# A change to a kernel

A Trainium2 kernel in raw Bass. Each change is traced through the code before it is run; then its result is given, and at the end why.

## The inputs

The reference program's inputs, by name, type and shape:

~~~text
x: float32 [625, 512]
src: int32 [20000]
dst: int32 [20000]
edge_type_3: int32 [20000]
node_type_3: int32 [625]
L0_gnn_W_rel: float32 [3, 512, 512]
L0_gnn_b_rel: float32 [3, 512]
L0_gnn_W_self: float32 [3, 512, 512]
L0_gnn_b_self: float32 [3, 512]
L0_ffn_ln_g: float32 [512]
L0_ffn_ln_b: float32 [512]
L0_ffn_wg_group: float32 [512, 4]
L0_ffn_wg_inner: float32 [4, 512, 8]
L0_ffn_W1: float32 [4, 8, 512, 64]
L0_ffn_b1: float32 [4, 8, 64]
L0_ffn_W2: float32 [4, 8, 64, 512]
L0_ffn_b2: float32 [4, 8, 512]
L0_ffn_gln_g: float32 [4, 512]
L0_ffn_gln_b: float32 [4, 512]
L1_gnn_W1l: float32 [512, 512]
L1_gnn_b1l: float32 [512]
L1_gnn_W1r: float32 [512, 512]
L1_gnn_W2l: float32 [512, 512]
L1_gnn_b2l: float32 [512]
L1_gnn_W2r: float32 [512, 512]
L1_gnn_ln1_w: float32 [512]
L1_gnn_ln1_b: float32 [512]
L1_gnn_ln2_w: float32 [512]
L1_gnn_ln2_b: float32 [512]
L1_ffn_ln_g: float32 [512]
L1_ffn_ln_b: float32 [512]
L1_ffn_w_r: float32 [8, 512]
L1_ffn_b_r: float32 [8]
L1_ffn_W1: float32 [8, 512, 2048]
L1_ffn_b1: float32 [8, 2048]
L1_ffn_W2: float32 [8, 2048, 512]
L1_ffn_b2: float32 [8, 512]
~~~

## The kernel

This version passes the check below. Parts that the changes do not touch are left out, as marked.

~~~python
from contextlib import ExitStack
import numpy as np
import concourse.bass as bass
from concourse import mybir
F32 = mybir.dt.float32
F32R = mybir.dt.float32r
F16 = mybir.dt.float16
I32 = mybir.dt.int32
U32 = mybir.dt.uint32
U16 = mybir.dt.uint16
ALU = mybir.AluOpType
ACT = mybir.ActivationFunctionType
AX = mybir.AxisListType
N = 625
D = 512
NT, TP = 5, 125
NP2 = N + 1
HALF = [(0, 314), (314, 312)]
KD = D // 128
E = 20000
ET = E // TP
UNR = 4
EG = ET // UNR
NR = 3
CW = NR * TP
SUB = [(0, 63), (63, 62)]
NS = NT * len(SUB)
FLAGS = [(0, 3), (3, 6), (6, 9), (9, 10)]
G0, E0 = 4, 8
NX = 8
DH = 2048
SLOTS = 256
NI = 12
# ... lines 34 to 36 left out
HU = 1024
STATIC = 36
# ... lines 39 to 58 stand in the diff
    if k < 6:
        return "work", WORK["SELF"] + 5 * (k - 2)
# ... lines 61 to 65 left out
def gnn_moe(nc, x_in, ids_in, ntype_in, rows_in, wstat, wmoe, gate_in, b1_0, b2_0, glnb_in,
            rb_in, b1_1, b2_1, out):
    with ExitStack() as ctx:
# ... lines 69 to 71 left out
        def sem(name):
            if name not in sems:
                sems[name] = ctx.enter_context(nc.semaphore(name))
            return sems[name]
        X = sb("X", [TP, NT, D])
        U = sb("U", [128, NT, D])
        Z = sb("Z", [128, NT, D])
        HB = sb("HB", [128, NT, D])
        rows = sb("rows", [TP, 6, D])
        raw = sb("raw", [128, RING, HU])
        wsp = sb("wsp", [128, RING, 2, HU], F32R)
        XT = sb("XT", [128, 2, KD, NP2], F32R)
# ... lines 84 to 89 left out
        ident = sb("ident", [128, 128])
        tri = sb("tri", [TP, TP], F16)
        ones = sb("ones", [128, 128], F32R)
# ... lines 93 to 98 left out
        mv = sb("mv", [TP, NT, 2])
        std = sb("std", [TP, NT])
        rs = sb("rs", [TP, NT])
# ... lines 102 to 106 left out
        p12 = sb("p12", [TP, NT, 5, 2])
# ... lines 108 to 120 left out
        gsl = sb("gsl", [TP, NT, 4])
        gcur = sb("gcur", [TP, NT, 2])
# ... lines 123 to 132 left out
        Y = big(TP, 0, 2, NR * NT, D)
# ... lines 134 to 144 left out
        XS = big(TP, 0, 2, NT, D)
        AT = big(TP, 2 * NT * D, 2, NT, NP2)
# ... lines 147 to 150 left out
        S = big(TP, o, NT, SLOTS)
# ... lines 152 to 154 left out
        ST = big(128, o, 2, N)
        o += 2 * N
        YS = big(128, o, 2, 2, D)
        assert o + 4 * D <= BIGW
        zf, uf, hf = flat(Z), flat(U), flat(HB)
# ... lines 160 to 171 left out
        gT = uf[0:8, 1256:1256 + NP2]
        bT = uf[0:8, 1882:1882 + D]
        i8 = hf[0:TP, 2000:2200].bitcast(U32).rearrange("p (a b n) -> p a b n", a=NT, b=5)
# ... lines 175 to 181 stand in the diff
        marked = uf[0:1, 0:800].rearrange("p (a c n) -> p a c n", a=2, c=NS)
        present = uf[0:1, 1024:1424].rearrange("p (c n) -> p c n", c=NS)
# ... lines 184 to 187 left out
        gsv = hf[0:TP, 1130:1170].rearrange("p (a n) -> p a n", a=NT)
        gw_raw = hf[:, 600:776].rearrange("p (a n) -> p a n", a=KD)
        mk = hf[:, 800:928]
# ... lines 191 to 195 left out
        s1 = hf[0:TP, 1250:1250 + NT * SLOTS].rearrange("p (a n) -> p a n", a=NT)
        hid = zf[:, 0:1024].rearrange("p (b c s) -> p b c s", b=2, c=2)
# ... lines 198 to 209 stand in the diff
        ln_std, ln_mom, ln_out = sem("ln_std"), sem("ln_moments"), sem("ln_out")
        xt_hi, y_hi, y_lo = sem("xt_hi"), sem("y_hi"), sem("y_lo")
        oh_ready, oh_used = sem("onehot_ready"), sem("onehot_used")
        ac_hi, ag_hi, ag_lo = sem("ac_hi"), sem("ag_hi"), sem("ag_lo")
        ex_in, ex_out = sem("exp_in"), sem("exp_out")
        gates_ready, gt_hi = sem("gates_ready"), sem("gates_t_hi")
        relu_done, f2_done, ht_hi, ht_lo = sem("relu_done"), sem("gated"), sem("ht_hi"), sem("ht_lo")
        xs_src, xs_hi, xs_lo = sem("xs_source"), sem("xs_hi"), sem("xs_lo")
# ... lines 218 to 227 stand in the diff
                                                  sem("ys_hi"), sem("ys_lo"))
        sc_full, sc_added = sem("scattered"), sem("scatter_added")
        out_done = sem("out_landed")
# ... lines 231 to 255 stand in the diff
            sp.wait_ge(out_done, 16)
        @block.gpsimd
        def _(pool):
            def io(o_, pattern, mul):
                pool.iota(o_, pattern, base=0, channel_multiplier=mul,
                          allow_small_or_imprecise_dtypes=True).then_inc(iotas, 1)
# ... lines 262 to 270 left out
            def lo(slot):
                pool.tensor_tensor(wsp[:, slot, 1, :], raw[:, slot, :],
                                   wsp[:, slot, 0, :].bitcast(F32), ALU.subtract).then_inc(weight_lo, 1)
            for n in range(STATIC):
                pool.wait_ge(weight_hi, n + 1)
                lo(n % RING)
            pool.wait_ge(rows_free, 4)
            io(siota, [[1, SLOTS]], 0)
            pool.wait_ge(items_ready, 1)
# ... lines 280 to 287 stand in the diff
                for r in range(n):
                    act.dma_start(rows[:, dst0 + r, :],
                                  rows_in[src0 + r:src0 + r + 1, :].partition_broadcast(TP)
                                  .rearrange("p a n -> p (a n)")).then_inc(sem_, 16)
            act.dma_start(gw_raw, gate_in).then_inc(small_in, 16)
            act.dma_start(nti[:, :], ntype_in).then_inc(small_in, 16)
            act.dma_start(b1c[:, :], b1_0).then_inc(small_in, 16)
# ... lines 295 to 298 left out
            def copy(dst, src, sem_):
                act.activation(dst, src, ACT.Copy).then_inc(sem_, 1)
            def hi_unit(k):
                if k >= STATIC // 2:
                    return
                for n in (2 * k, 2 * k + 1):
                    act.wait_ge(raw_in[n % RING], 16 * (n // RING + 1))
                    if k >= 2:
                        kind, v = unit_end(k - 2)
                        act.wait_ge(work_full if kind == "work" else acc_full, v)
                    copy(wsp[:, n % RING, 0, :], raw[:, n % RING, :], weight_hi)
            def norm(name):
                act.wait_ge(ln_mom, LN[name] + 1)
# ... lines 312 to 322 stand in the diff
                    copy(XS[:, 0, j, :], (U, U, Z)[s][0:TP, j, :], xs_hi)
# ... lines 324 to 330 left out
            def gate_exp(s):
                act.wait_ge(ex_in, s + 1)
                act.activation(ex[:, :, :], ex[:, :, :], ACT.Exp).then_inc(ex_out, 1)
# ... lines 334 to 409 left out
            norm("c2")
            norm("x3")
# ... lines 412 to 420 stand in the diff
                act.wait_ge(raw_in[k % RING], i * (16 * PER_ITEM // RING)
                            + 16 * ((STATIC + k) // RING + 1))
# ... lines 423 to 464 left out
        def _(pe):
            w = [0]
            a = [0]
            def work():
                k = w[0]
                if k >= 3:
                    pe.wait_ge(work_drained, k - 2)
                w[0] += 1
                return bank_w(k)
            def acc(j):
                if a[0] >= NT:
                    pe.wait_ge(acc_drained, a[0] - NT + 1)
                a[0] += 1
                return ps[j]
            def three(o_, terms, start, stop):
                last = None
                for n, (lh, ll, rh, rl) in enumerate(terms):
                    for m, (l, r) in enumerate([(lh, rh), (lh, rl), (ll, rh)]):
                        last = pe.matmul(o_, l, r, start=start and n == 0 and m == 0,
                                         stop=stop and n == len(terms) - 1 and m == 2)
                return last
            def weights(k):
# ... lines 487 to 501 stand in the diff
            def logits(name, c0, n):
                assert w[0] == WORK[name]
                for t0, tw in HALF:
                    three(work()[0:n, 0:tw],
                          [(gw[:, 0, kc, c0:c0 + n], gw[:, 1, kc, c0:c0 + n],
                            XT[:, 0, kc, t0:t0 + tw], XT[:, 1, kc, t0:t0 + tw])
                           for kc in range(KD)], True, True).then_inc(work_full, 1)
            def logits_back(name, src, n):
                assert w[0] == WORK[name]
                b = work()
                for j in range(NT):
                    last = pe.transpose(b[0:TP, n * j:n * j + n], src[0:n, TP * j:TP * j + TP],
                                        ident[0:n, 0:n])
# ... lines 515 to 522 stand in the diff
                for j in range(NT):
                    rows_by(work()[0:TP, :], XT, j, r).then_inc(work_full, 1)
# ... lines 525 to 543 left out
            for c in range(NT):
# ... lines 545 to 547 left out
                for h, (d0, dw) in enumerate(SUB):
# ... lines 549 to 552 left out
                    with pe.Fori(first, end) as it:
                        for u in range(UNR):
                            pe.wait_ge(oh_ready, before + it * UNR + (u + 1))
                            for j in range(NT):
                                last = pe.matmul(
# ... lines 558 to 561 left out
                            last.then_inc(oh_used, 1)
                for j in range(NT):
                    pe.matmul(ps[j][0:TP, 0:CW], zero[:, 0:TP], zero[:, 0:CW],
                              start=False, stop=True).then_inc(acc_full, 1)
# ... lines 566 to 577 stand in the diff
            logits("LI", 4, 32)
            pe.wait_ge(work_drained, WORK["LIB"])
            logits_back("LIB", logT[0], 32)
            pe.wait_ge(gates_ready, 1)
            for width, sl in ((32, None), (G0, 4)):
                for t0, t1 in PARTS:
                    b = work()
                    for j in range(t0, t1):
                        src = (gat[:, j, 0:4, :].rearrange("p a b -> p (a b)") if sl is None
                               else gat[:, j, 4, 0:G0])
                        last = pe.transpose(b[0:width, TP * (j - t0):TP * (j - t0 + 1)], src,
# ... lines 589 to 604 left out
            def second(g, k):
                weights(k)
                pe.wait_ge(ht_lo, 8 * (g + 1))
                for j in range(NT):
                    sl = slice(TP * j, TP * j + TP)
                    b = acc(j)[0:TP, :]
                    three(b, [(HT[:, g % 2, 0, cc, sl], HT[:, g % 2, 1, cc, sl], wpart(k, cc, 0),
                               wpart(k, cc, 1)) for cc in range(KD)], True, False)
                    three(b, [(IW[:, 0, sl], IW[:, 1, sl], B2[:, 0, g, :], B2[:, 1, g, :])],
                          False, True).then_inc(acc_full, 1)
            hidden(0, 6)
            hidden(1, 7)
            second(0, 8)
# ... lines 618 to 631 stand in the diff
                banks = [acc(j)[0:TP, :] for j in range(NT)]
# ... lines 633 to 635 left out
                if s == 0:
                    pe.wait_ge(at_lo, NT)
                    for c0, cw in HALF:
                        b = work()
                        for part in range(2):
                            for j in range(NT):
                                last = pe.matmul(b[:, 0:cw], ones[0:TP, :], AT[:, part, j, c0:c0 + cw],
# ... lines 643 to 652 left out
                pe.wait_ge(ag_lo, 2 * KD * (s + 1))
                for j in range(NT):
                    three(banks[j], [(AG[:, 0, kc, TP * j:TP * j + TP], AG[:, 1, kc, TP * j:TP * j + TP],
# ... lines 656 to 666 stand in the diff
            logits_back("LRB", logT[0], NX)
            pe.wait_ge(sel_ready, 1)
# ... lines 669 to 673 left out
            for j in range(NT):
                last = pe.matmul(b[:, 64:72], ones_h[:, :], sel16[:, j, :], start=j == 0, stop=j == NT - 1)
            last.then_inc(work_full, 1)
            for t0, t1 in PARTS:
                b = work()
                for j in range(t0, t1):
                    last = pe.transpose(b[0:NX, TP * (j - t0):TP * (j - t0 + 1)], gat[:, j, 0, :],
# ... lines 681 to 697 stand in the diff
                for dk in range(KD):
                    if dk >= 2:
                        pe.wait_ge(xc_lo, i * KD + (KD + dk - 1))
                    elif not isinstance(i, int):
                        pe.wait_ge(sc_added, i * NT + NT)
                    for j in range(NT):
                        for part in range(2):
                            last = pe.matmul(ps[6 + dk % 2][:, 0:SLOTS],
# ... lines 706 to 708 left out
            def scatter(i):
                pe.wait_ge(st_ready, i + 1)
                pe.wait_ge(ys_lo, i * 2 + 2)
                for j in range(NT):
                    if j >= 2:
                        pe.wait_ge(sc_added, i * NT + (j - 1))
                    for h in range(2):
                        for part in range(2):
                            last = pe.matmul(ps[6 + j % 2][0:TP, :], ST[:, h, TP * j:TP * j + TP],
                                             YS[:, part, h, :], start=h == 0 and part == 0,
                                             stop=h == 1 and part == 1)
                    last.then_inc(sc_full, 1)
# ... lines 721 to 727 stand in the diff
                        for f in range(2):
# ... lines 729 to 739 left out
                    else:
                        pe.wait_ge(hd_lo, i * 16 + (2 * q + 2))
                        for h in range(tiles):
                            hs = slice(128 * h, 128 * h + 128)
                            last = three(ps[h][:, :],
                                         [(HD[:, q % 2, 0, f, hs], HD[:, q % 2, 1, f, hs],
                                           wh[:, f, :], wl[:, f, :]) for f in range(2)], q == 0, q == 7)
                            if q == 7:
                                last.then_inc(o_full, 2 // tiles)
# ... lines 749 to 754 stand in the diff
                    item(i, 2)
# ... lines 756 to 759 left out
        def _(dve):
            steps = [0]
            def did(ins):
                ins.then_inc(step, 1)
                steps[0] += 1
            def settle():
                dve.wait_ge(step, steps[0])
            def minus(dst, src, hi, sem_=None):
                ins = dve.tensor_tensor(dst, src, hi.bitcast(F32), ALU.subtract)
                if sem_ is None:
                    did(ins)
                else:
                    ins.then_inc(sem_, 1)
            def stat(j, src):
                did(dve.bn_stats(stats[:, j, :], src[0:TP, j, :]))
            def moments(name):
                settle()
                for j in range(NT):
                    ins = dve.bn_aggr(mv[:, j, :], stats[:, j, :])
                    if j < NT - 1:
                        did(ins)
                ins.then_inc(ln_mom, 1)
                dve.wait_ge(ln_std, LN[name] + 1)
                did(dve.reciprocal(rs[:, :], std[:, :]))
                settle()
            def norm(name, src, dst, ready=0):
                for j in range(ready, NT):
                    stat(j, src)
                moments(name)
                for j in range(NT):
# ... lines 790 to 796 stand in the diff
                for j in range(NT):
                    did(dve.scalar_tensor_tensor(dst[0:TP, j, :], src[0:TP, j, :], mv[:, j, 0:1],
# ... lines 799 to 806 stand in the diff
                    dve.wait_ge(work_full, WORK[name] + q + 1)
                    dve.tensor_copy(to[:, c0:c0 + cw], bank_w(WORK[name] + q)[0:n, 0:cw]
                                    ).then_inc(work_drained, 1)
# ... lines 810 to 824 stand in the diff
                    for p in range(n):
# ... lines 826 to 843 left out
                for c, (o_, last) in enumerate(((gat, False), (eqt, True))):
# ... lines 845 to 850 left out
                    did(dve.tensor_tensor(o_[:, :, 0:n, :], o_[:, :, 0:n, :],
                                          p12[:, :, 0:n, c:c + 1].to_broadcast(shape), ALU.mult))
                settle()
# ... lines 854 to 867 stand in the diff
            did(dve.tensor_copy(etype, ids[:, 2, :]))
            dve.wait_ge(small_in, 80)
# ... lines 870 to 872 left out
            minus(gw[:, 1, :, :], gw_raw, gw[:, 0, :, :])
# ... lines 874 to 882 stand in the diff
            for t in range(1, NR):
                settle()
# ... lines 885 to 891 stand in the diff
            for n in range(NR * NT):
                k = WORK["Y"] + n
# ... lines 894 to 997 left out
            dve.nop().then_inc(rows_free, 1)
# ... lines 999 to 1007 stand in the diff
            dve.wait_ge(work_full, k + 1)
# ... lines 1009 to 1096 left out
            hidden(2)
            settle()
# ... lines 1099 to 1104 stand in the diff
                    weigh(g, j)
                settle()
                for j in range(NT):
# ... lines 1108 to 1120 stand in the diff
            transposed("T3")
            for j in range(NT):
                dve.wait_ge(xs_hi, j + 1)
# ... lines 1124 to 1138 left out
            def conv(s):
# ... lines 1140 to 1152 left out
                for j in range(NT):
                    n = ACC[("C1", "C2")[s]] + j
                    dve.wait_ge(acc_full, n + 1)
                    dve.tensor_tensor(Z[0:TP, j, :], ps[j][0:TP, :], rows[:, 3 * s, :],
                                      ALU.add).then_inc(acc_drained, 1)
# ... lines 1158 to 1167 stand in the diff
            transposed("T4")
            for j in range(NT):
                dve.wait_ge(xs_hi, NT + j + 1)
# ... lines 1171 to 1182 left out
            for j in range(NT):
                did(dve.scalar_tensor_tensor(X[:, j, :], Z[0:TP, j, :], rs[:, j:j + 1],
                                             X[:, j, :], ALU.mult, ALU.add))
            settle()
# ... lines 1187 to 1208 stand in the diff
                              rbt[:, :].unsqueeze(1).to_broadcast([TP, NT, NX]), ALU.add
# ... lines 1210 to 1217 stand in the diff
            did(dve.tensor_tensor(gsb, it, idxf[:, :, 0, 1:2].to_broadcast(shape), ALU.is_equal))
# ... lines 1219 to 1226 stand in the diff
            did(dve.tensor_scalar(cum[:, 1, :], b[:, 64:72], 0.5, None, ALU.is_gt))
            for lim in (SLOTS + 0.5, 2 * SLOTS + 0.5):
# ... lines 1229 to 1260 left out
            dve.tensor_copy(items[:, 0:NI], itf[:, :]).then_inc(items_ready, 1)
            did(dve.tensor_scalar(cbase, cbase, float(SLOTS), None, ALU.mult))
            settle()
            dve.tensor_tensor(gsv, b[0:TP, 0:40].rearrange("p (a b) -> p a b", a=NT),
# ... lines 1265 to 1303 stand in the diff
            def s_second(j):
                return dve.scalar_tensor_tensor(S[:, j, :], siota, gcur[:, j, 1:2], s1[:, j, :],
                                                ALU.is_equal, ALU.add)
            dve.wait_ge(iotas, 9)
            for j in range(NT):
                did(s_first(j))
            settle()
# ... lines 1311 to 1321 stand in the diff
                    dve.wait_ge(xc_hi, done + (dk + 1))
                    minus(XC[:, 1, dk, :], ps[6 + dk % 2][:, 0:SLOTS], XC[:, 0, dk, :], xc_lo)
            def scattered(i):
                for j in range(NT):
                    dve.wait_ge(sc_full, i * NT + (j + 1))
# ... lines 1327 to 1332 stand in the diff
                    ins.then_inc(loop, 1)
                def hidden_low(q):
                    for f in range(2):
                        n = 2 * q + f
                        dve.wait_ge(hd_hi, i * 16 + (n + 1))
# ... lines 1338 to 1347 stand in the diff
                    n += 1
# ... lines 1349 to 1352 left out
                    for c in range(2):
                        loop_did(dve.scalar_tensor_tensor(junk, R4[:, c, :], sid[:, h:h + 1],
                                                          R4[:, 2 + c, :], ALU.is_equal, ALU.mult,
                                                          accum_out=gs[:, h, c:c + 1]))
# ... lines 1357 to 1362 stand in the diff
                loop_did(dve.tensor_scalar(gcur[:, :, :], gcur[:, :, :], -float(SLOTS), None, ALU.add))
# ... lines 1364 to 1370 left out
                for j in range(NT):
# ... lines 1372 to 1377 stand in the diff
                for h in range(2):
                    dve.wait_ge(o_full, i * 2 + (h + 1))
                    dve.tensor_scalar(ysf[:, h, :], ps[h][:, :], gsum[:, h:h + 1], None,
                                      ALU.mult).then_inc(ys_done, 1)
# ... lines 1382 to 1408 left out
    rows = [a["L0_gnn_b_rel"], a["L0_gnn_b_self"], a["L0_ffn_ln_g"][None], a["L0_ffn_ln_b"][None],
            a["L0_ffn_gln_g"]]
# ... lines 1411 to 1429 left out
~~~

## The check

Each version is built for the chip and then run in the instruction-level simulator with its race detector on. The run must end, and the outputs must be finite and agree with the reference within bounds. A version can fail by a data race, a semaphore race, a deadlock, NaN or inf, wrong values, a read of memory that it has not written, or a refusal by the build. The simulator fills memory that was never written with NaN and refuses most reads of bytes that still belong to an earlier tile.

## Change 1, to the kernel above

~~~diff
--- before.py
+++ after.py
@@ -39,20 +39,27 @@
 PER_ITEM = 16
 RING = 4
 PARTS = [(0, 3), (3, 5)]
+SPAN = [(0, 313), (313, 312)]
 WORK, ACC = {}, {}
 _n = 0
-for _name, _uses in [("T0", 8), ("Y", 15), ("FLAG", 4), ("SELF", 15), ("AGG", 5), ("T1", 8), ("LG", 2), ("T2", 8),
-                     ("LGB", 1), ("LI", 2), ("LIB", 1), ("GT", 4), ("FF", 64), ("GB", 5), ("T3", 8),
-                     ("DEG", 2), ("AG1", 8), ("T4", 8), ("AG2", 8), ("T5", 8), ("LR", 2), ("LRB", 1), ("POS", 1),
-                     ("GX", 2), ("FB", 5), ("DG", 5), ("END", 0)]:
+for _name, _uses in [("T0", 5), ("Y", 15), ("FLAG", 4), ("SELF", 15), ("AGG", 5), ("T1", 5), ("LG", 2), ("T2", 5),
+                     ("LGB", 1), ("LI", 2), ("LIB", 1), ("GT", 4), ("FF", 64), ("GB", 5), ("T3", 5),
+                     ("DEG", 2), ("AG1", 8), ("T4", 5), ("AG2", 8), ("T5", 5), ("LR", 2), ("LRB", 1),
+                     ("POS", 1), ("GX", 2), ("DGT", 2), ("END", 0)]:
     WORK[_name] = _n
     _n += _uses
 _n = 0
-for _name, _uses in [("CNT", 25), ("MOE", 20), ("C1", 5), ("C2", 5), ("END", 0)]:
+for _name, _uses in [("CNT", 25), ("MOE", 20), ("C1", 5), ("C2", 5), ("FB", 5), ("DG", 8), ("END", 0)]:
     ACC[_name] = _n
     _n += _uses
 LN = {n: i for i, n in enumerate(["x0", "x1", "z", "g0", "g1", "g2", "g3", "x2", "c1", "c2", "x3", "w0"])}
 LN_OUT = {n: i for i, n in enumerate(["x0", "x1", "x2", "x3"])}
+def on_vector(k):
+    return k % 4 == 3
+def pool_lows(k):
+    return k + 1 - (k + 1) // 4
+def vector_lows(k):
+    return (k + 1) // 4
 def unit_end(k):
     if k < 3:
         return "work", WORK["Y"] + 5 * (k + 1)
@@ -175,7 +182,8 @@
         b2f = hf[0:32, 0:D]
         b2m = hf[0:32, D:2 * D]
         R4 = uf[:, 0:4 * N].rearrange("p (a n) -> p a n", a=4)
-        dg = [hf[0:TP, 500 * i:500 * i + 500].rearrange("p (a n) -> p a n", a=4) for i in range(2)]
+        g4T = hf[0:4, 0:N]
+        pick = zf[0:4, 0:512].rearrange("p (v n) -> p v n", v=4)
         gsb = hf[0:TP, 1040:1080].rearrange("p (a n) -> p a n", a=NT)
         eq1 = hf[0:TP, 1080:1120].rearrange("p (a n) -> p a n", a=NT)
         cbase = hf[0:128, 1120:1128]
@@ -198,12 +206,12 @@
         ysf = zf[:, 1024:2048].rearrange("p (a n) -> p a n", a=2)
         siota = rows[:, 5, 0:SLOTS]
         ps = [ctx.enter_context(nc.psum_tensor(f"bank{i}", [128, 512], F32)) for i in range(8)]
-        x_in_s, ids_in_s, small_in = sem("x_landed"), sem("ids_landed"), sem("small_landed")
+        x_in_s, ids_in_s, small_in = [sem(f"x_landed{j}") for j in range(NT)], sem("ids_landed"), sem("small_landed")
         rows_in_s = [sem(f"rows_landed{i}") for i in range(4)]
         bt_in = [sem(f"bias_rows_landed{i}") for i in range(2)]
         b2_in = sem("b2_landed")
         raw_in = [sem(f"raw_landed{i}") for i in range(RING)]
-        weight_hi, weight_lo = sem("weight_hi"), sem("weight_lo")
+        weight_hi, weight_lo, weight_lo_v = sem("weight_hi"), sem("weight_lo"), sem("weight_lo_by_vector")
         work_full, work_drained = sem("work_full"), sem("work_drained")
         acc_full, acc_drained = sem("acc_full"), sem("acc_drained")
         iotas, step = sem("iotas_made"), sem("vector_step")
@@ -218,10 +226,11 @@
         at_hi, at_lo = sem("at_hi"), sem("at_lo")
         flags_ready, spans_ready = sem("chunk_flags_ready"), sem("spans_ready")
         zeros_ready = sem("zeros_ready")
-        consts_ready, u_free, z_done = sem("constants_ready"), sem("u_free"), sem("z_done")
+        consts_ready, u_free, z_done, c1_done = (sem("constants_ready"), sem("u_free"), sem("z_done"),
+                                                 sem("conv1_normed"))
         rows_free = sem("rows_free")
-        sel_ready, diag_ready, items_ready = sem("sel_ready"), sem("diag_ready"), sem("items_ready")
-        route_ready, s_ready, st_ready = sem("route_ready"), sem("s_ready"), sem("st_ready")
+        sel_ready, gsl_ready, items_ready = sem("sel_ready"), sem("slots_ready"), sem("items_ready")
+        s_ready, st_ready = sem("s_ready"), sem("st_ready")
         xc_full, xc_hi, xc_lo = sem("xc_full"), sem("xc_hi"), sem("xc_lo")
         h_full, hid_done, hd_hi, hd_lo = sem("h_full"), sem("hid_done"), sem("hd_hi"), sem("hd_lo")
         w2_used, o_full, ys_done, ys_hi, ys_lo = (sem("w2_used"), sem("o_full"), sem("ys_done"),
@@ -231,25 +240,33 @@
         block = ctx.enter_context(nc.Block())
         def bank_w(k):
             return ps[5 + k % 3]
+        def blocks(k):
+            return bank_w(k)[:, 0:KD * TP].rearrange("p (a n) -> p a n", a=KD)
         @block.sync
         def _(sp):
-            sp.dma_start(X[:, :, :], x_in).then_inc(x_in_s, 16)
+            for j in range(NT):
+                sp.dma_start(X[:, j, :], x_in[:, j, :]).then_inc(x_in_s[j], 16)
             sp.dma_start(ids, ids_in).then_inc(ids_in_s, 16)
             for n in range(STATIC):
                 if n >= RING:
                     sp.wait_ge(weight_lo, n - RING + 1)
                 sp.dma_start(raw[:, n % RING, :], wstat[n]).then_inc(raw_in[n % RING], 16)
+            def slot_free(i, k):
+                if on_vector(k):
+                    sp.wait_ge(weight_lo_v, i * 4 + (1 + vector_lows(k - RING)))
+                else:
+                    sp.wait_ge(weight_lo, i * 12 + (STATIC + pool_lows(k - RING)))
             sp.wait_ge(items_ready, 1)
             n_items = sp.value_load(items[0:1, NI:NI + 1], min_val=1, max_val=NI)
             with sp.Fori(0, n_items) as i:
                 e = sp.value_load(items[0:1, bass.ds(i, 1)], min_val=0, max_val=NX - 1)
                 for k in range(PER_ITEM):
-                    sp.wait_ge(weight_lo, i * PER_ITEM + (STATIC + k - RING + 1))
+                    slot_free(i, k)
                     sp.dma_start(raw[:, k % RING, :],
                                  wmoe[bass.ds(e, 1), k].rearrange("a p n -> (a p) n")
                                  ).then_inc(raw_in[k % RING], 16)
             for k in range(RING):
-                sp.wait_ge(weight_lo, n_items * PER_ITEM + (STATIC + k - RING + 1))
+                slot_free(n_items, k)
                 sp.dma_start(raw[:, k, :], wmoe[0, k]).then_inc(raw_in[k], 16)
             sp.wait_ge(sc_added, n_items * NT + NT)
             sp.dma_start(out, X[:, :, :]).then_inc(out_done, 16)
@@ -280,8 +297,9 @@
             n_items = pool.value_load(items[0:1, NI:NI + 1], min_val=1, max_val=NI)
             with pool.Fori(0, n_items) as i:
                 for k in range(PER_ITEM):
-                    pool.wait_ge(weight_hi, i * PER_ITEM + (STATIC + k + 1))
-                    lo(k % RING)
+                    if not on_vector(k):
+                        pool.wait_ge(weight_hi, i * PER_ITEM + (STATIC + k + 1))
+                        lo(k % RING)
         @block.scalar
         def _(act):
             def rows_load(dst0, src0, n, sem_):
@@ -312,11 +330,9 @@
                 act.activation(std[:, :], mv[:, :, 1], ACT.Sqrt, bias=epst[:, 0:1]).then_inc(ln_std, 1)
             def transposed(name):
                 k = WORK[name]
-                for dk in range(KD):
-                    for a, b in PARTS:
-                        act.wait_ge(work_full, k + 1)
-                        copy(XT[:, 0, dk, TP * a:TP * b], bank_w(k)[:, 0:TP * (b - a)], xt_hi)
-                        k += 1
+                for j in range(NT):
+                    act.wait_ge(work_full, k + j + 1)
+                    copy(XT[:, 0, :, TP * j:TP * j + TP], blocks(k + j), xt_hi)
             def split_rows(s):
                 for j in range(NT):
                     act.wait_ge(xs_src, NT * s + j + 1)
@@ -412,9 +428,9 @@
             norm("w0")
             transposed("T5")
             split_rows(2)
-            gate_exp(1)
             act.wait_ge(u_free, 2)
             act.dma_start(bT, b2_1).then_inc(bt_in[1], 16)
+            gate_exp(1)
             act.wait_ge(items_ready, 1)
             act.wait_ge(work_drained, WORK["END"])
             def hi_item(i, k):
@@ -487,15 +503,15 @@
                 pe.wait_ge(weight_lo, 2 * k + 2)
             def wpart(k, kc, part, c0=0, cw=D):
                 return wsp[:, (2 * k) % RING + kc // 2, part, (kc % 2) * D + c0:(kc % 2) * D + c0 + cw]
-            def transpose(name, src):
+            def transpose(name, src, ready, before):
                 assert w[0] == WORK[name]
-                for dk in range(KD):
-                    for t0, t1 in PARTS:
-                        b = work()
-                        for j in range(t0, t1):
-                            last = pe.transpose(b[:, TP * (j - t0):TP * (j - t0 + 1)],
-                                                src[0:TP, j, 128 * dk:128 * dk + 128], ident[0:TP, 0:TP])
-                        last.then_inc(work_full, 1)
+                for j in range(NT):
+                    pe.wait_ge(ready, before + j + 1)
+                    b = work()
+                    for dk in range(KD):
+                        last = pe.transpose(b[:, TP * dk:TP * dk + TP],
+                                            src[0:TP, j, 128 * dk:128 * dk + 128], ident[0:TP, 0:TP])
+                    last.then_inc(work_full, 1)
             def rows_by(o_, src, j, k):
                 return three(o_, [(src[:, 0, kc, TP * j:TP * j + TP], src[:, 1, kc, TP * j:TP * j + TP],
                                    wpart(k, kc, 0), wpart(k, kc, 1)) for kc in range(KD)], True, True)
@@ -515,8 +531,7 @@
                 last.then_inc(work_full, 1)
             pe.nop().then_inc(oh_used, UNR + ET)
             pe.wait_ge(consts_ready, 1)
-            pe.wait_ge(ln_out, NT)
-            transpose("T0", U)
+            transpose("T0", U, ln_out, 0)
             pe.wait_ge(work_drained, WORK["Y"])
             for r in range(NR):
                 weights(r)
@@ -566,12 +581,10 @@
                 if c >= 1:
                     messages(c - 1)
             messages(NT - 1)
-            pe.wait_ge(ln_out, NT * (LN_OUT["x1"] + 1))
-            transpose("T1", U)
+            transpose("T1", U, ln_out, NT * LN_OUT["x1"])
             pe.wait_ge(work_drained, WORK["LG"])
             logits("LG", 0, G0)
-            pe.wait_ge(z_done, 1)
-            transpose("T2", Z)
+            transpose("T2", Z, z_done, 0)
             pe.wait_ge(work_drained, WORK["LG"] + 2)
             logits_back("LGB", logT[1], G0)
             pe.wait_ge(work_drained, WORK["LGB"])
@@ -618,14 +631,13 @@
             hidden(2, 9)
             second(1, 10)
             hidden(3, 11)
-            second(2, 12)
             pe.wait_ge(bt_in[0], 16)
             for j in range(NT):
                 pe.matmul(work()[0:TP, :], gT[0:G0, TP * j:TP * j + TP], bT[0:G0, :], start=True,
                           stop=True).then_inc(work_full, 1)
+            second(2, 12)
             second(3, 13)
-            pe.wait_ge(ln_out, NT * (LN_OUT["x2"] + 1))
-            transpose("T3", U)
+            transpose("T3", U, ln_out, NT * LN_OUT["x2"])
             def conv(s, k):
                 weights(k)
                 pe.wait_ge(work_drained, w[0])
@@ -656,11 +668,9 @@
                                       wpart(k + 1, kc, 0), wpart(k + 1, kc, 1))
                                      for kc in range(KD)], False, True).then_inc(acc_full, 1)
             conv(0, 14)
-            pe.wait_ge(xs_src, 2 * NT)
-            transpose("T4", U)
+            transpose("T4", U, xs_src, NT)
             conv(1, 16)
-            pe.wait_ge(xs_src, 3 * NT)
-            transpose("T5", Z)
+            transpose("T5", Z, xs_src, 2 * NT)
             pe.wait_ge(work_drained, WORK["LR"])
             logits("LR", 36, NX)
             pe.wait_ge(work_drained, WORK["LRB"])
@@ -681,17 +691,19 @@
                                         ident[0:TP, 0:TP])
                 last.then_inc(work_full, 1)
             pe.wait_ge(bt_in[1], 16)
-            pe.wait_ge(work_drained, WORK["FB"])
-            for j in range(NT):
-                pe.matmul(work()[0:TP, :], gT[:, TP * j:TP * j + TP], bT, start=True,
-                          stop=True).then_inc(work_full, 1)
-            for j in range(NT):
-                pe.wait_ge(diag_ready, j + 1)
-                pe.matmul(work()[:, 0:4 * TP], ones[0:TP, :].bitcast(F32), dg[j % 2].rearrange("p a n -> p (a n)"),
-                          start=True, stop=True).then_inc(work_full, 1)
-            assert w[0] == WORK["END"] and a[0] == ACC["END"]
+            pe.wait_ge(work_drained, WORK["DGT"])
+            for j in range(NT):
+                pe.matmul(acc(j)[0:TP, :], gT[:, TP * j:TP * j + TP], bT, start=True,
+                          stop=True).then_inc(acc_full, 1)
+            pe.wait_ge(gsl_ready, 1)
+            for t0, t1 in PARTS:
+                b = work()
+                for j in range(t0, t1):
+                    last = pe.transpose(b[0:4, TP * (j - t0):TP * (j - t0 + 1)], gsl[:, j, :],
+                                        ident[0:TP, 0:TP])
+                last.then_inc(work_full, 1)
+            assert w[0] == WORK["END"]
             pe.wait_ge(work_drained, WORK["END"])
-            pe.wait_ge(acc_drained, ACC["END"])
             n_items = pe.value_load(items[0:1, NI:NI + 1], min_val=1, max_val=NI)
             def gather(i):
                 pe.wait_ge(s_ready, i + 2)
@@ -721,7 +733,10 @@
             def item(i, tiles):
                 pe.wait_ge(xc_lo, i * KD + KD)
                 for m, (kind, q) in enumerate(ORDER):
-                    pe.wait_ge(weight_lo, i * PER_ITEM + (STATIC + m + 1))
+                    if on_vector(m):
+                        pe.wait_ge(weight_lo_v, i * 4 + (1 + vector_lows(m)))
+                    else:
+                        pe.wait_ge(weight_lo, i * 12 + (STATIC + pool_lows(m)))
                     wh = wsp[:, m % RING, 0, :].rearrange("p (a n) -> p a n", a=KD if kind == "h" else 2)
                     wl = wsp[:, m % RING, 1, :].rearrange("p (a n) -> p a n", a=KD if kind == "h" else 2)
                     if kind == "h":
@@ -749,6 +764,13 @@
                         if q < 7:
                             last.then_inc(w2_used, 1)
             gather(-1)
+            for q, (c0, cw) in enumerate(2 * SPAN):
+                for v in (2 * (q // 2), 2 * (q // 2) + 1):
+                    b = acc(a[0] % NT)
+                    pe.matmul(b[:, 0:cw], pick[:, v, :], g4T[:, c0:c0 + cw], start=True,
+                              stop=True).then_inc(acc_full, 1)
+            assert a[0] == ACC["END"]
+            pe.wait_ge(acc_drained, ACC["END"])
             with pe.Fori(0, n_items) as i:
                 wide = pe.value_load(items[0:1, bass.ds(i + (NI + 1), 1)], min_val=0, max_val=1)
                 with pe.If(wide > 0):
@@ -790,7 +812,7 @@
                     dve.tensor_scalar(dst[0:TP, j, :], src[0:TP, j, :], mv[:, j, 0:1], rs[:, j:j + 1],
                                       ALU.subtract, ALU.mult).then_inc(ln_out, 1)
                 dve.wait_ge(ln_out, NT * (LN_OUT[name] + 1))
-            def norm_rows(name, src, dst, weight, bias, ready=0):
+            def norm_rows(name, src, dst, weight, bias, ready, done):
                 for j in range(ready, NT):
                     stat(j, src)
                 moments(name)
@@ -799,8 +821,8 @@
                                                  weight, ALU.subtract, ALU.mult))
                 settle()
                 for j in range(NT):
-                    did(dve.scalar_tensor_tensor(dst[0:TP, j, :], dst[0:TP, j, :], rs[:, j:j + 1],
-                                                 bias(j), ALU.mult, ALU.add))
+                    dve.scalar_tensor_tensor(dst[0:TP, j, :], dst[0:TP, j, :], rs[:, j:j + 1],
+                                             bias, ALU.mult, ALU.add).then_inc(done, 1)
             def logits(name, to):
                 n = to.shape[0]
                 for q, (c0, cw) in enumerate(HALF):
@@ -810,15 +832,12 @@
             xt_n = [0]
             def transposed(name):
                 k = WORK[name]
-                for dk in range(KD):
-                    for t0, t1 in PARTS:
-                        xt_n[0] += 1
-                        dve.wait_ge(work_full, k + 1)
-                        dve.wait_ge(xt_hi, xt_n[0])
-                        sl = slice(TP * t0, TP * t1)
-                        minus(XT[:, 1, dk, sl], bank_w(k)[:, 0:TP * (t1 - t0)], XT[:, 0, dk, sl],
-                              work_drained)
-                        k += 1
+                for j in range(NT):
+                    xt_n[0] += 1
+                    dve.wait_ge(work_full, k + j + 1)
+                    dve.wait_ge(xt_hi, xt_n[0])
+                    sl = slice(TP * j, TP * j + TP)
+                    minus(XT[:, 1, :, sl], blocks(k + j), XT[:, 0, :, sl], work_drained)
             def gates(n, s):
                 settle()
                 for j in range(NT):
@@ -854,14 +873,22 @@
                 did(dve.tensor_tensor(gat[:, :, 0:n, :], gat[:, :, 0:n, :], eqt[:, :, 0:n, :], ALU.add))
                 settle()
             dve.nop().then_inc(oh_ready, ET)
-            dve.wait_ge(iotas, 8)
-            did(dve.tensor_scalar(ident[:, :], mk[:, :], 0.0, None, ALU.is_equal))
             did(dve.memset(ones[:, :].bitcast(F32), 1.0))
-            did(dve.tensor_scalar(tri[:, :], mk[0:TP, 0:TP], 0.0, None, ALU.is_gt))
             did(dve.memset(ones_h[:, :], 1.0))
             did(dve.memset(epst[:, :], EPS))
             did(dve.memset(tot[:, :, N:NP2], 0))
             did(dve.memset(LGT[:, :, 4, 4:8], NEG))
+            dve.wait_ge(iotas, 1)
+            did(dve.tensor_scalar(ident[:, :], mk, 0.0, None, ALU.is_equal))
+            did(dve.tensor_scalar(tri[:, :], mk[0:TP, 0:TP], 0.0, None, ALU.is_gt))
+            settle()
+            dve.nop().then_inc(consts_ready, 1)
+            for j in range(NT):
+                dve.wait_ge(x_in_s[j], 16)
+                stat(j, X)
+            norm("x0", X, U, NT)
+            transposed("T0")
+            dve.wait_ge(iotas, 8)
             dve.wait_ge(ids_in_s, 16)
             did(dve.tensor_copy(es, ids[:, 0, :]))
             did(dve.tensor_copy(ek, ids[:, 1, :]))
@@ -874,9 +901,6 @@
             for t in range(NR):
                 did(dve.tensor_scalar(mask[:, t, :], ntf[:, :], float(t), None, ALU.is_equal))
             settle()
-            dve.nop().then_inc(consts_ready, 1)
-            dve.wait_ge(x_in_s, 16)
-            norm("x0", X, U)
             dve.wait_ge(rows_in_s[0], 96)
             for j in range(NT):
                 did(dve.tensor_scalar(HB[0:TP, j, :], rows[:, 3, :], mask[:, 0, j:j + 1], None, ALU.mult))
@@ -885,7 +909,6 @@
                 for j in range(NT):
                     did(dve.scalar_tensor_tensor(HB[0:TP, j, :], rows[:, 3 + t, :], mask[:, t, j:j + 1],
                                                  HB[0:TP, j, :], ALU.mult, ALU.add))
-            transposed("T0")
             def y_low(n):
                 dve.wait_ge(y_hi, n + 1)
                 minus(Y[:, 1, n, :], ytmp[n % 3], Y[:, 0, n, :], y_lo)
@@ -999,9 +1022,7 @@
             norm("x1", X, U, NT - 1)
             transposed("T1")
             dve.wait_ge(rows_in_s[1], 96)
-            norm_rows("z", U, Z, rows[:, 0, :], lambda j: rows[:, 1, :])
-            settle()
-            dve.nop().then_inc(z_done, 1)
+            norm_rows("z", U, Z, rows[:, 0, :], rows[:, 1, :], 0, z_done)
             logits("LG", logT[1])
             transposed("T2")
             k = WORK["LGB"]
@@ -1099,6 +1120,11 @@
             group(1)
             hidden(3)
             settle()
+            for j in range(NT):
+                k = WORK["GB"] + j
+                dve.wait_ge(work_full, k + 1)
+                dve.tensor_tensor(X[:, j, :], bank_w(k)[0:TP, :], X[:, j, :], ALU.add).then_inc(work_drained, 1)
+            dve.wait_ge(work_drained, WORK["GB"] + NT)
             for g in (2, 3):
                 group(g)
                 for j in range(NT):
@@ -1108,13 +1134,6 @@
                     did(dve.scalar_tensor_tensor(X[:, j, :], HB[0:TP, j, :], ga[:, j:j + 1],
                                                  X[:, j, :], ALU.mult, ALU.add))
                 settle()
-                if g == 2:
-                    for j in range(NT):
-                        k = WORK["GB"] + j
-                        dve.wait_ge(work_full, k + 1)
-                        dve.tensor_tensor(X[:, j, :], bank_w(k)[0:TP, :], X[:, j, :],
-                                          ALU.add).then_inc(work_drained, 1)
-                    dve.wait_ge(work_drained, WORK["GB"] + NT)
             dve.nop().then_inc(rows_free, 1)
             norm("x2", X, U)
             dve.nop().then_inc(xs_src, NT)
@@ -1158,10 +1177,10 @@
                     dve.wait_ge(acc_drained, n + 1)
                     stat(j, Z)
             conv(0)
-            norm_rows("c1", Z, Z, rows[:, 1, :], lambda j: rows[:, 2, :], NT)
-            settle()
+            norm_rows("c1", Z, Z, rows[:, 1, :], rows[:, 2, :], NT, c1_done)
             dve.nop().then_inc(rows_free, 1)
             for j in range(NT):
+                dve.wait_ge(c1_done, j + 1)
                 dve.scalar_tensor_tensor(U[0:TP, j, :], Z[0:TP, j, :], 0.0, U[0:TP, j, :],
                                          ALU.max, ALU.add).then_inc(xs_src, 1)
             dve.wait_ge(xs_src, 2 * NT)
@@ -1187,22 +1206,17 @@
             norm("x3", X, U)
             for j in range(NT):
                 stat(j, U)
-            moments("w0")
             dve.wait_ge(rows_in_s[3], 32)
-            for j in range(NT):
-                did(dve.scalar_tensor_tensor(Z[0:TP, j, :], U[0:TP, j, :], mv[:, j, 0:1],
-                                             rows[:, 0, :], ALU.subtract, ALU.mult))
-            settle()
-            for j in range(NT):
-                dve.scalar_tensor_tensor(Z[0:TP, j, :], Z[0:TP, j, :], rs[:, j:j + 1],
-                                         rows[:, 1, :], ALU.mult, ALU.add).then_inc(xs_src, 1)
-            dve.wait_ge(xs_src, 3 * NT)
+            norm_rows("w0", U, Z, rows[:, 0, :], rows[:, 1, :], NT, xs_src)
             dve.nop().then_inc(rows_free, 1)
             transposed("T5")
+            for j in range(NT):
+                did(dve.tensor_tensor(X[:, j, :], X[:, j, :], U[0:TP, j, :], ALU.add))
             logits("LR", logT[0][0:NX])
-            for j in range(NT):
-                dve.wait_ge(xs_hi, 2 * NT + j + 1)
-                minus(XS[:, 1, j, :], Z[0:TP, j, :], XS[:, 0, j, :], xs_lo)
+            settle()
+            dve.nop().then_inc(u_free, 1)
+            did(dve.memset(ST.bitcast(F32), 0.0))
+            dve.memset(YS.bitcast(F32), 0.0).then_inc(ys_lo, 2)
             k = WORK["LRB"]
             dve.wait_ge(work_full, k + 1)
             dve.tensor_tensor(LGT[:, :, 0, :], bank_w(k)[0:TP, 0:40].rearrange("p (a b) -> p a b", a=NT),
@@ -1210,8 +1224,6 @@
                               ).then_inc(work_drained, 1)
             dve.wait_ge(work_drained, k + 1)
             gates(1, 1)
-            for j in range(NT):
-                did(dve.tensor_tensor(X[:, j, :], X[:, j, :], U[0:TP, j, :], ALU.add))
             shape = [TP, NT, NX]
             it = iota[:, 0:8].unsqueeze(1).to_broadcast(shape)
             did(dve.tensor_tensor(eq1, it, idxf[:, :, 0, 0:1].to_broadcast(shape), ALU.is_equal))
@@ -1219,8 +1231,12 @@
             settle()
             did(dve.tensor_tensor(sel16, eq1, gsb, ALU.add))
             settle()
-            dve.nop().then_inc(u_free, 1)
             dve.nop().then_inc(sel_ready, 1)
+            for j in range(NT):
+                dve.wait_ge(xs_hi, 2 * NT + j + 1)
+                minus(XS[:, 1, j, :], Z[0:TP, j, :], XS[:, 0, j, :], xs_lo)
+            dve.wait_ge(xs_lo, 3 * NT)
+            did(dve.tensor_copy(pick, ident[0:4, 0:4].unsqueeze(2).to_broadcast([4, 4, 128])))
             k = WORK["POS"]
             dve.wait_ge(work_full, k + 1)
             b = bank_w(k)
@@ -1265,39 +1281,28 @@
                               cbase[0:TP, :].unsqueeze(1).to_broadcast(shape), ALU.add
                               ).then_inc(work_drained, 1)
             dve.wait_ge(work_drained, k + 1)
-            did(dve.tensor_tensor(eq1, eq1, gsv, ALU.mult))
-            did(dve.tensor_tensor(gsb, gsb, gsv, ALU.mult))
-            settle()
-            did(dve.tensor_reduce(gsl[:, :, 0], eq1, AX.X, ALU.add))
-            did(dve.tensor_reduce(gsl[:, :, 1], gsb, AX.X, ALU.add))
-            did(dve.tensor_copy(gsl[:, :, 2:4], p12[:, :, 0, :]))
-            settle()
-            did(dve.tensor_copy(gcur[:, :, :], gsl[:, :, 0:2]))
             for n in range(2):
                 k = WORK["GX"] + n
                 t0, t1 = PARTS[n]
                 dve.wait_ge(work_full, k + 1)
                 dve.tensor_copy(gT[:, TP * t0:TP * t1], bank_w(k)[0:NX, 0:TP * (t1 - t0)]
                                 ).then_inc(work_drained, 1)
-            for j in range(NT):
-                k = WORK["FB"] + j
+            did(dve.tensor_tensor(eq1, eq1, gsv, ALU.mult))
+            did(dve.tensor_tensor(gsb, gsb, gsv, ALU.mult))
+            settle()
+            did(dve.tensor_reduce(gsl[:, :, 0], eq1, AX.X, ALU.add))
+            did(dve.tensor_reduce(gsl[:, :, 1], gsb, AX.X, ALU.add))
+            did(dve.tensor_copy(gsl[:, :, 2:4], p12[:, :, 0, :]))
+            settle()
+            did(dve.tensor_copy(gcur[:, :, :], gsl[:, :, 0:2]))
+            settle()
+            dve.nop().then_inc(gsl_ready, 1)
+            for n in range(2):
+                k = WORK["DGT"] + n
+                t0, t1 = PARTS[n]
                 dve.wait_ge(work_full, k + 1)
-                dve.tensor_tensor(X[:, j, :], bank_w(k)[0:TP, :], X[:, j, :], ALU.add
-                                  ).then_inc(work_drained, 1)
-            for j in range(NT):
-                k = WORK["DG"] + j
-                if j >= 2:
-                    dve.wait_ge(work_full, k - 1)
-                for v in range(4):
-                    ins = dve.tensor_scalar(dg[j % 2][:, v, :], ident[0:TP, 0:TP], gsl[:, j, v:v + 1],
-                                            None, ALU.mult)
-                ins.then_inc(diag_ready, 1)
-                dve.wait_ge(work_full, k + 1)
-                dve.tensor_copy(R4[:, :, TP * j:TP * j + TP],
-                                bank_w(k)[:, 0:4 * TP].rearrange("p (a n) -> p a n", a=4)
+                dve.tensor_copy(g4T[:, TP * t0:TP * t1], bank_w(k)[0:4, 0:TP * (t1 - t0)]
                                 ).then_inc(work_drained, 1)
-            dve.wait_ge(work_drained, WORK["END"])
-            settle()
             loop = sem("item_step")
             def s_first(j):
                 return dve.tensor_scalar(s1[:, j, :], siota, gcur[:, j, 0:1], None, ALU.is_equal)
@@ -1311,11 +1316,11 @@
             for j in range(NT):
                 ins = s_second(j)
             ins.then_inc(s_ready, 1)
-            did(dve.memset(ps[1][:, :], 0.0))
-            did(dve.memset(ST.bitcast(F32), 0.0))
-            dve.memset(YS.bitcast(F32), 0.0).then_inc(ys_lo, 2)
-            settle()
-            dve.nop().then_inc(st_ready, 1)
+            for j in range(NT):
+                n = ACC["FB"] + j
+                dve.wait_ge(acc_full, n + 1)
+                dve.tensor_tensor(X[:, j, :], ps[j][0:TP, :], X[:, j, :], ALU.add).then_inc(acc_drained, 1)
+            dve.wait_ge(acc_drained, ACC["FB"] + NT)
             def gathered(done):
                 for dk in range(KD):
                     dve.wait_ge(xc_full, done + (dk + 1))
@@ -1327,6 +1332,18 @@
                     dve.tensor_tensor(X[:, j, :], ps[6 + j % 2][0:TP, :], X[:, j, :],
                                       ALU.add).then_inc(sc_added, 1)
             gathered(0)
+            n = ACC["DG"]
+            for q, (c0, cw) in enumerate(2 * SPAN):
+                for v in (2 * (q // 2), 2 * (q // 2) + 1):
+                    dve.wait_ge(acc_full, n + 1)
+                    dve.tensor_copy(R4[:, v, c0:c0 + cw], ps[n % NT][:, 0:cw]).then_inc(acc_drained, 1)
+                    n += 1
+            dve.wait_ge(acc_drained, ACC["END"])
+            did(dve.memset(ps[1][:, :], 0.0))
+            settle()
+            dve.nop().then_inc(st_ready, 1)
+            dve.wait_ge(weight_lo, STATIC)
+            dve.nop().then_inc(weight_lo_v, 1)
             n_items = dve.value_load(items[0:1, NI:NI + 1], min_val=1, max_val=NI)
             with dve.Fori(0, n_items) as i:
                 def loop_did(ins):
@@ -1338,10 +1355,15 @@
                         minus(HD[:, q % 2, 1, f, :], hid[:, q % 2, f, :], HD[:, q % 2, 0, f, :], hd_lo)
                 def at(n):
                     dve.wait_ge(loop, i * CHAIN + n)
+                def weight_low(k):
+                    dve.wait_ge(weight_hi, i * PER_ITEM + (STATIC + k + 1))
+                    minus(wsp[:, k % RING, 1, :], raw[:, k % RING, :], wsp[:, k % RING, 0, :], weight_lo_v)
+                weight_low(3)
                 hidden_low(0)
                 hidden_low(1)
                 scattered(i)
                 hidden_low(2)
+                weight_low(7)
                 n = 0
                 for h in range(2):
                     loop_did(dve.tensor_scalar(stmp, R4[:, 0, :], sid[:, h:h + 1], None, ALU.is_equal))
@@ -1357,6 +1379,8 @@
                         n += 1
                         at(n)
                     hidden_low(3 + h)
+                    if h == 1:
+                        weight_low(11)
                 dve.tensor_tensor(gsum[:, :], gs[:, :, 0], gs[:, :, 1], ALU.add).then_inc(st_ready, 1)
                 loop_did(dve.tensor_scalar(sid[:, :], sid[:, :], float(SLOTS), None, ALU.add))
                 n += 1
@@ -1372,6 +1396,7 @@
                     ins = s_second(j)
                 ins.then_inc(s_ready, 1)
                 hidden_low(6)
+                weight_low(15)
                 hidden_low(7)
                 gathered(i * KD + KD)
                 dve.wait_ge(st_ready, i + 2)
~~~

### Trace

1. Inventory in diff order.
- WORK/ACC: T tables 8→5, FB moved to ACC, DG becomes 8 ACC uses, DGT 2 WORK uses.
- New views `g4T` = hf[0:4, 0:625] and `pick` = zf[0:4, 0:512]; `dg` goes.
- Semaphores: x_landed0..4, weight_lo_v, c1_done, gsl_ready; diag_ready and route_ready go.
- SP: X loaded in five DMAs; `slot_free` for the raw ring.
- Pool: skips k=3,7,11,15.
- ACT: `transposed` per row tile; bT DMA before `gate_exp(1)`.
- PE: `transpose` per j with a progressive wait; GB before second(2); FB in acc banks; DGT; DG matmuls after gather(-1).
- DVE: constants and x0 reordered, `norm_rows` with a done semaphore, GB earlier, ST/YS memsets earlier, XS lows later, pick, DG copies, `weight_low`.

2. Transposes. Four blocks of 125 fill columns 0..499 of a 512-column bank. PE increments work_full once per j; ACT copies `blocks(k + j)` and increments xt_hi; DVE waits both, then drains. Both readers of the bank are therefore ordered. Could ACT overwrite XT while PE still reads it? T2's transposes follow logits LG on PE, matmuls complete in program order, and ACT waits T2's work_full. Closed by that wait.

3. Ready bases. ln_out gives 1..5 for x0, 6..10 for x1 and 11..15 for x2; the bases are 0, 5, 10. xs_src gets 5 from the nop, 6..10 after c1, 11..15 from w0; T4 starts at 5 and T5 at 10. z_done gives 1..5 with base 0. All match.

4. Start. `ident` now waits `iotas` at 1, so mk must be the first iota; the pool's io calls are left out. The epst memset precedes the `settle()` inside moments. PE first needs gw at LG; DVE settles after the gw and mask work, long before T1. X tile j waits x_landed_j at 16, one DMA per semaphore.

5. rows_free after c1. Formerly `settle()` stood before the nop. A nop is a sequencer instruction, and the Trainium skill's PSUM page says its increment can fire while earlier engine work is in flight. Does the next load overwrite something being read? In flight are the second-pass reads of rows[:, 2, :]. rows_in_s[3] reaches 32, two row DMAs, and its consumer reads rows 0 and 1. The first-pass reads of row 1 finished at the inner `settle()`; row 0 was read under acc_drained waits. The sets are disjoint, taking that load's destinations to be the rows its consumer reads.

6. rows_free after w0. The wait on xs_src 15 is gone. In flight are reads of row 1, while the pool then writes siota in row 5. Also disjoint.

7. c1 reads back Z: each ReLU-add waits `c1_done` at j+1, so the read-after-write on one engine is covered. The w0 writes of Z are read by DVE only after T5 and xs_hi, both behind xs_src.

8. GB order. PE issues hidden(3), GB, second(2), second(3); DVE runs group(1), hidden(3), GB, group(2), group(3). WORK order remains FF then GB, and second uses ACC. X is settled before GB and work_drained GB+5 is awaited after. The ACT position of the bT[0] load is left out.

9. u_free 2. X+=U is settled before the nop; T4's reads of U ended before. ACT then loads bT before waiting for exp input, which DVE produces without needing bT. No cycle.

10. ST/YS memsets. AT may share these bytes. Its last readers are conv(1) matmuls, and DVE has passed acc_full for C2, T5 and LR. S is written later at its own view. XS low writes follow; the loop already needs XS beside ST. Nothing collides in the printed layout.

11. pick. Z is read by T5, by ACT (xs_hi) and by the XS lows; `dve.wait_ge(xs_lo, 3 * NT)` precedes the write. It is [4, 4, 128], equal to ident[p, v] broadcast. PE's reading is covered by gsl_ready, raised after settles. Does ACT's hid overwrite pick early? hid needs h_full, behind PE's DG matmuls. Closed. Other zf tenants during routing are left out.

12. g4T spans hf 0..624, clear of gsb at 1040 and s1 at 1250. Each GX and DGT copy increments work_drained; PE waits END before DG. DVE drains GX before producing gsl, as PE issues them.

13. ACC. CNT 25+20+5+5 puts FB at 55..59, banks 0..4, and DG at 60..67, banks 0,1,2,3,4,0,1,2. DVE reads ps[n % 5] from n=60. PE's first DG waits acc_drained 56; DVE drains FB before `gathered(0)`. Both sides take spans of 313 and 312 for v 0,1 and then 2,3, so R4 is filled completely. R4 covers gT and bT, but its first copy follows acc_full of all FB.

14. ps[1] memset now comes after gathered(0), so xc_lo no longer orders it. Which item matmul touches ps[1]? The printed one is the second-layer product with h=1, waiting `hd_lo` at 2, and hidden_low(0) follows the memset and its settle. The first-layer banks are left out; banks 0 and 1 hold the output, 6 and 7 gather/scatter.

15. Ring counts. pool_lows(15)=12, vector_lows(15)=4. slot_free at i=0: k=0 gives 36-2=34 (slot 0's last static use n=32 needs 33); k=1 gives 35; k=2 gives 36; k=3 needs weight_lo_v 1, raised after weight_lo 36. At i=1: k=0 needs 46, the tenth... pool low of item 0 is k=12 (pool_lows(12)=10). k=3 needs 5, after low(15). PE m=3 needs 2, m=7 needs 3, m=15 needs 5. After the loop the same forms hold.

16. Cycle test. DVE's weight_low(7) waits hi(7), needing PE past m=3; hidden_low(0..2) are before it. weight_low(11) follows hidden_low(4), weight_low(15) follows hidden_low(6). With h and output steps alternating, each needed hi depends only on step m-4, already fed. ORDER itself is left out. The operands are raw and bitcast wsp in SBUF, writing F32R as other `minus` calls do.

17. Weighing. No printed line yields a fault. The riskiest new access is the rows reload after an unguarded nop; it closes through the two-row load, whose `rows_in_s[3], 32` matches rows 0 and 1. Remaining doubt lies in the first iota, ORDER and hidden tenants of zf. The forecast is a pass.

Verdict before the run: it passes the check (chance of passing: 77 in 100).

### Result

The version passed the check.

## Why change 1 passed

A near version failed with a data race:

~~~text
RaceCondition: Single-core race (core 0)
WRITE(Z) without proper synchronization with prior op READ(Z) which is DVE instruction #1138, but this WRITE is only synchronized with DVE instructions through #1137.
Prior Instruction I-8058 : DVE TensorTensor wait:S[xs_hi]>=11 out=[dt.float32r@BIG_set+2560:[[19110, 125], [1, 512]]] in=[dt.float32@Z_set:[[2560, 125], [1, 512]], dt.float32@BIG_set:[[19110, 125], [1, 512]]] op=AluOpType.subtract  update:S[xs_lo]++1
Current Instruction I-8067 : DVE TensorCopy out=[dt.float32@Z_set:[[2560, 4], [1, 512]]] in=[dt.float32@ident_set:[[128, 4], [1, 4], [0, 128]]]  update:S[vector_step]++1
~~~

From that version to this one:

~~~diff
--- before.py
+++ after.py
@@ -1236,4 +1236,5 @@
                 dve.wait_ge(xs_hi, 2 * NT + j + 1)
                 minus(XS[:, 1, j, :], Z[0:TP, j, :], XS[:, 0, j, :], xs_lo)
+            dve.wait_ge(xs_lo, 3 * NT)
             did(dve.tensor_copy(pick, ident[0:4, 0:4].unsqueeze(2).to_broadcast([4, 4, 128])))
             k = WORK["POS"]
~~~

The tightest spot is the new `pick` view, `zf[0:4, 0:512]`, which lies over row tile 0 of Z. The moved loop `minus(XS[:, 1, j, :], Z[0:TP, j, :], XS[:, 0, j, :], xs_lo)` reads Z just before `pick` is written. These subtractions increment `xs_lo`, not `step`, and no `settle()` stands between them and the write of `pick`. `dve.wait_ge(xs_lo, 3 * NT)` waits for 15, the count after the last of the third set of five.

The near version lacks only that wait. Its message pairs the TensorTensor that waited `xs_hi` at 11, which is j = 0, with the TensorCopy from `ident` into four partitions and columns 0 to 511 of Z. The copy was synchronized only through instruction #1137, and the read is #1138. The deciding rule lies behind the message: on DVE the checker wants a semaphore wait or an explicit drain even between a read and a later overlapping write on the same engine. Whether the near version would go wrong on a chip is not run. Four more subtractions stand between the pair.

The other readers of Z are closed too: `transposed("T5")` waits for PE's transposes, and `xs_hi` reaches 15 after ACT's copies. In the kernel before the change `pick` did not exist.

The trace in hindsight. The forecast was right. Step 11 decided the dangerous place: it lists T5, ACT and the XS lows as readers of Z and quotes `dve.wait_ge(xs_lo, 3 * NT)` before the write. Step 17 ranked the rows reload as riskier, though the near version failed at `pick`. Recounted: ACC FB at 55 to 59, DG at 60 to 67, ring waits 34, 35, 36 and 46 all hold. Steps 4, 5, 8, 10, 14 and 16 rest partly on left-out lines: the first iota, the reloaded rows, the position of the first bias load, the layout offset, the hidden banks and `ORDER`. The pass shows that the checker met no fault there.

To carry over. When a new view is laid over a buffer whose reads were moved to just before its first write, check that the wait between them counts an increment made by the last of those reads or by a later compute instruction of their engine, even on one engine; a `settle()` that counts only steps issued before the reads does not cover them.
